# A change to a kernel

A Trainium2 kernel in raw Bass. Each change is traced through the code before it is run; then its result is given, and at the end why.

## The inputs

From the reference program:

~~~python
kernel_name = 'mk_conv_preact_d2_conv_nhwc256_80073b'
_drawn_inputs = setup_inputs
def setup_inputs(seed: int = 0):
    np.random.seed(seed)
    _w = jnp.asarray
    def _rec_inputs():
        import jax
        import jax.numpy as jnp
        _gk = jax.random.key(seed)
        x = -0.000125 + 0.9999 * jax.random.normal(jax.random.fold_in(_gk, 1), (8, 128, 128, 256), jnp.float32)
        return x
    x = _rec_inputs()
    def _L0_conv_setup():
        import jax, jax.numpy as jnp
        import numpy as np
        B, H, W, C = (8, 128, 128, 256)
        key = jax.random.key(seed)
        k1, k2 = jax.random.split(key)
        x = jax.random.normal(k1, (B, H, W, C), dtype=jnp.float32)
        gamma = jax.random.normal(k2, (), dtype=jnp.float32)
        return {'x': x, 'gamma': gamma}
    _L0_conv_all = _L0_conv_setup()
    _L0_conv_in = {k: v for k, v in _L0_conv_all.items() if k in ('gamma', )}
    del _L0_conv_all
    def _L1_conv_setup():
        import jax, jax.numpy as jnp
        import numpy as np
        B, H, W, C = (32, 64, 64, 256)
        CROP = 48
        ITER_N = 5
        def _conv2d_same(y, w, b):
            out = jax.lax.conv_general_dilated(y, w, window_strides=(1, 1), padding='SAME', dimension_numbers=('NHWC', 'HWIO', 'NHWC'))
            return out + b
        key = jax.random.key(seed)
        k0, k1, k2 = jax.random.split(key, 3)
        x = jax.random.normal(k0, (B, H, W, C), dtype=jnp.float32)
        w1 = jax.random.normal(k1, (3, 3, C, C), dtype=jnp.float32) * 0.02
        b1 = jnp.zeros((C,), dtype=jnp.float32)
        w2 = jax.random.normal(k2, (3, 3, C, C), dtype=jnp.float32) * 0.02
        b2 = jnp.zeros((C,), dtype=jnp.float32)
        return {'x': x, 'w1': w1, 'b1': b1, 'w2': w2, 'b2': b2}
    _L1_conv_all = _L1_conv_setup()
    _L1_conv_in = {k: v for k, v in _L1_conv_all.items() if k in ('w1', 'b1', 'w2', 'b2', )}
    del _L1_conv_all
    return {
        "x": x,
        "L0_conv_gamma": _L0_conv_in["gamma"],
        "L1_conv_w1": _L1_conv_in["w1"],
        "L1_conv_b1": _L1_conv_in["b1"],
        "L1_conv_w2": _L1_conv_in["w2"],
        "L1_conv_b2": _L1_conv_in["b2"],
    }
def setup_inputs(seed=0):
    import zlib
    import numpy as np
    out = dict(_drawn_inputs(seed))
    spreads = {'L1_conv_b1': (0.0, 0.8), 'L1_conv_b2': (0.0, 0.3)}
    factors = {'L1_conv_w1': 200.0, 'L1_conv_w2': 8.0}
    for name, (base, spread) in spreads.items():
        noise = np.random.default_rng([zlib.crc32(name.encode()), seed]).standard_normal(out[name].shape)
        drawn = base * np.exp(spread * noise) if base else spread * noise
        out[name] = jnp.asarray(drawn.astype(out[name].dtype))
    for name, factor in factors.items():
        out[name] = (out[name] * factor).astype(out[name].dtype)
    return out
~~~

## The kernel

This version passes the check below. Parts that the changes do not touch are left out, as marked.

~~~python
import concourse.bass as bass
from concourse import mybir
from contextlib import ExitStack
f32 = mybir.dt.float32
f16 = mybir.dt.float16
ALU = mybir.AluOpType
ACT = mybir.ActivationFunctionType
AX = mybir.AxisListType
B, H, W_, C = 8, 128, 128, 256
N = H * W_
P = 128
KB = C // P
GN = C // 32
CROP = 48
CR0 = (H - CROP) // 2
M = CROP * CROP
NJ = M // C
NS_ITER = 5
EPS = 1e-5
CT = 8
CHUNKS = N // (P * CT)
AG = 4
XA = 4
CYC_A = CHUNKS // XA
GPC = XA * CT // AG
AG_PER_CHUNK = CT // AG
HL = 4
H_AHEAD, L_AHEAD = HL - 1, HL - 2
POOL_ALONE, POOL_BESIDE = (0, 1, 3, 4, 6), (0, 1, 2, 3, 4, 5, 6, 7)
DVE_ALONE, DVE_BESIDE = (tuple(q for q in range(GPC) if q not in pool) for pool in (POOL_ALONE, POOL_BESIDE))
XC = 4
CG = CT // 2
FIRST_LOADS = (3, 5, 7, 9)
CROP_LOADS = (11, 13)
GRAN = CHUNKS * CG
GCYC = XC * CG
TB = 2
HT = 4
OB = 2
AHEAD = 2
CW = 2 * CROP
CTILES = M // CW
UPX = 3 * CW
UNITS = M // UPX
UROWS = UPX // NJ
CROPMM = [(jj, m) for jj in range((NJ + 1) // 2) for m in range(KB)]
FIRST = [("gram", 0), ("sums", 2), ("assemble", 1), ("mirror", 1)] + [("crop", 1)] * UNITS + [
    ("means", 1), ("stats", 2), ("rows", 1), ("outer", 1), ("scores", 1), ("maxima", 1), ("exp", 1), ("softmax", 1), ("scale", 1),
    ("matrix", 1), ("split", 1), ("weights", 3), ("squares", 3), ("stats1", 3)] + [("crop_product", 1)] * len(CROPMM) + [
    ("cov", 2)]
FIRST[0] = ("gram", GRAN - sum(c for _, c in FIRST))
SECOND = [("cov_assemble", 1), ("cov_mirror", 1), ("trace", 2), ("normal", 1)] + [("zy", 1), ("tyz", 1)] * (NS_ITER - 2) + [
    ("zv", 2), ("w1", 1), ("alpha", 2), ("gate", 0)]
NAMES = [name for name, _ in FIRST + SECOND]
STEADY = [(c, 0) for _, c in FIRST] + [(0, a) for _, a in SECOND]
A_IN_STEADY = sum(a for _, a in STEADY)
assert A_IN_STEADY % GPC == 0, A_IN_STEADY
A_AT = {"crop": 4, "means": 1, "rows": 1, "maxima": 1, "softmax": 1, "weights": 2, "squares": 1, "stats1": 1,
        "crop_product": 4, "cov": 1, "cov_assemble": 1, "cov_mirror": 1, "trace": 1, "normal": 1,
        "zy": 3, "tyz": 3, "zv": 2, "w1": 1, "alpha": 1, "gate": 1}
def spread(totals):
    plan = []
    for i, name in enumerate(NAMES):
        n, seen, total = NAMES.count(name), NAMES[:i].count(name), totals.get(name, 0)
        plan.append(total * (seen + 1) // n - total * seen // n)
    return plan
OPENING = [(0, a) for a in spread(A_AT)]
assert sum(a for _, a in OPENING) == CYC_A * GPC
LAST = [1] * (len(SECOND) - 1) + [0]
CLOSING = [(c - sum(LAST) * (name == "gram"), 0) for name, c in FIRST] + [(c, 0) for c in LAST]
assert all(min(counts) >= 0 for counts in STEADY + CLOSING)
DVE_LINKS = 45
A_CYCLES_BESIDE = A_IN_STEADY // GPC
def adds_before(b, alone, beside):
    steady = A_CYCLES_BESIDE * beside + (CYC_A - A_CYCLES_BESIDE) * alone + 1
    first_two = CYC_A * (alone + beside) + 2
    if isinstance(b, int) and b < 2:
        return b * (CYC_A * alone + 1)
    return b * steady + (first_two - 2 * steady)
def adds_in_cycle(b, i, alone, beside):
    before = adds_before(b, alone, beside) + i * alone
    return before if isinstance(b, int) and b == 0 else before + A_CYCLES_BESIDE * (beside - alone)
def gsums_before(i, j=0):
    n = sum(1 if jj == 0 else min(2, NJ - 2 * jj) for jj, _ in CROPMM[:i])
    return n + j
def filling(plan, c_step, a_step, a_ahead=0):
    at = [0, 0, 0]
    def a_run(g):
        if g + a_ahead < CYC_A * GPC:
            a_step(g + a_ahead)
    def fill(stage):
        assert NAMES[at[0]] == stage, (NAMES[at[0]], stage)
        for kind, step in ((0, c_step), (1, a_run)):
            for _ in range(plan[at[0]][kind]):
                step(at[1 + kind])
                at[1 + kind] += 1
        at[0] += 1
        if at[2] == 0 and at[0] + 1 < len(plan) and plan[at[0] + 1][1] and not any(a for _, a in plan[:at[0] + 1]):
            for first in range(a_ahead):
                a_step(first)
    return fill
def build(nc, x, gamma, w1, b1, w2, b2, out):
    x_chunks = x.rearrange("b h w c -> (b h w) c").rearrange("(n p t) c -> n p (t c)", p=P, t=CT)
    out_chunks = out.rearrange("b h w c -> (b h w) c").rearrange("(n p t) c -> n p (t c)", p=P, t=CT)
    x_crop = x[:, CR0:CR0 + CROP, CR0:CR0 + CROP, :].rearrange("b (t r) w c -> b r w t c", r=2)
    tap = [w[1, 1, :, :].rearrange("(k p) n -> p k n", p=P) for w in (w1, w2)]
    ctx = ExitStack()
    with ctx:
        def sb(name, shape, dt=f32):
            return ctx.enter_context(nc.sbuf_tensor(name, shape, dt))
        def sem(name):
            return ctx.enter_context(nc.semaphore(name))
        xa = sb("xa", [P, XA, CT * C])
        hl = sb("hl", [P, HL, AG, 2 * C], f16)
        accp = sb("accp", [P, AG * C])
        accd = sb("accd", [P, AG * C])
        xc = sb("xc", [P, XC, CT * C])
        hT = sb("hT", [P, HT, 2, 2, P], f16)
        lT = sb("lT", [P, HT, 2, 2, P], f16)
        ob = sb("ob", [P, OB, CT * C])
        wf = sb("wf", [P, KB, 2, C], f16)
        beta = sb("beta", [P, C])
        gsum = sb("gsum", [P, KB, C])
        xcr = sb("xcr", [CW, CTILES, C])
        xcT = sb("xcT", [P, KB, 2, M], f16)
        ghl = sb("ghl", [P, KB, NJ, 2, C], f16)
        g32 = sb("g32", [P, 2, 2 * C])
        Sx = sb("Sx", [P, KB, C + 2])
        S, rhs2 = Sx[:, :, 0:C], Sx[:, :, C:C + 2]
        Cm = sb("Cm", [P, KB, C])
        V = sb("V", [P, KB, C])
        Wm = sb("Wm", [P, KB, C])
        wsp = sb("wsp", [P, KB, 2, C], f16)
        prod = sb("prod", [P, KB, C])
        e0 = prod[:, :, :].rearrange("p k c -> p (k c)")
        YZ = sb("YZ", [P, KB, 2, C])
        e1 = YZ[:, 0, :, :].rearrange("p a c -> p (a c)")[:, 0:3 * P]
        Tm = V
        dg = g32[:, :, :].rearrange("p a (n c) -> p (a n) c", c=P)[:, 0:3 * KB, :].rearrange("p (n k) c -> p n k c", k=KB)
        ident = sb("ident", [P, P])
        i15 = sb("i15", [P, KB, C])
        onesf = sb("onesf", [P, P])
        zero16 = sb("zero16", [P, 2 * C], f16)
# ... lines 144 to 179 left out
        def bank(name):
            return ctx.enter_context(nc.psum_tensor(name, [P, 512], f32))
        P0, P1, MA, MB = bank("P0"), bank("P1"), bank("MA"), bank("MB")
        TP = [bank(f"TP{i}") for i in range(TB)]
        OP = [bank(f"OP{i}") for i in range(TB)]
        def cov_banks(a_of, c_of):
            return (P0, P1) if c_of is not None else (TP[0], TP[1])
        const_in = sem("const_in")
        const_ok = sem("const_ok")
# ... lines 189 to 205 left out
        e = {n: sem("e_" + n) for n in (
            "gram e0 e1 tdone s01 mirror acc sbc st gst ve r dg rows means expo den wsp_h wsp wdone wT_ps wT proj "
            "st1 gst1 ve1 r1 nb1 cov e0c e1c tdonec s01c mirrorc td sc trps tr sq z0 y0ps y0 "
            "v1 zvps y0c w1ps z2 ez ab dg2 rows2 wfh wf crop_free").split()}
        block = ctx.enter_context(nc.Block())
        @block.sync
        def _(sp):
            def load_a(n4, g, first=False):
                if not first:
                    free = sp.snap(n4 * 2 + 2 * (g + 1))
                    sp.wait_ge(l_done, free)
                    sp.wait_ge(xa_free_pool, free)
                sp.dma_start(xa[:, g % XA, :], x_chunks[n4 + g]).then_inc(xa_in[g % XA], 16)
            def load_cycles(b, lo, hi):
                with sp.Fori(lo, hi) as i:
                    n4 = sp.snap(b * CHUNKS + i * XA)
                    for s in range(XA):
                        load_a(n4, s)
            def load_crop(b, r):
                if not isinstance(b, int) or b > 0:
                    sp.wait_ge(e["crop_free"], b)
                sp.dma_start(xcr[r * CROP:(r + 1) * CROP, :, :], x_crop[b, r]).then_inc(crop_in, 16)
            def load_c(b, c):
                sp.wait_ge(t_done, b * GRAN + (c + 1) * CG)
                sp.dma_start(xc[:, c % XC, :], x_chunks[b * CHUNKS + c]).then_inc(xc_in[c % XC], 16)
            def store(b, c):
                complete = sp.snap(b * (GRAN // 2) + ((c + 1) * CG // 2 + 1))
                sp.wait_ge(even_done, complete)
                sp.wait_ge(odd_done, complete)
                sp.dma_start(out_chunks[b * CHUNKS + c], ob[:, c % OB, :]).then_inc(stored[c % OB], 16)
# ... lines 236 to 244 left out
            load_a(0, 3, first=True)
            load_cycles(0, 1, CYC_A)
            for r in range(2):
                load_crop(0, r)
            load_cycles(1, 0, 1)
            for r in range(2):
                load_crop(1, r)
            load_cycles(1, 1, CYC_A)
            for c in range(XC):
                load_c(0, c)
            with sp.Fori(1, B - 1) as b:
# ... lines 256 to 265 left out
                for s in range(XA):
                    load_a(ba * CHUNKS + 2 * XA, s)
                    load_c(b, s)
                load_cycles(ba, 3, CYC_A)
            for b in (B - 2, B - 1):
                for c in range(CHUNKS):
# ... lines 272 to 279 left out
        def _(pool):
# ... lines 281 to 296 left out
            pool.sem_inc(odd_done, 1)
            def add_group(before, b64, g, sums):
                cyc, q = divmod(g, GPC)
                if q not in sums:
                    return
                k, s = sums.index(q), q // 2
                done = cyc * len(sums) + k + 1
                pool.wait_ge(xa_in[s], b64 + 16 * (cyc + 1))
                pool.wait_ge(accp_done, before + done)
                grp_x = xa[:, s, (q % 2) * AG * C:(q % 2 + 1) * AG * C]
                nc.gpsimd.tensor_tensor(accp[:, :], accp[:, :], grp_x, ALU.add).then_inc(accp_done, 1)
                if k + 1 == len(sums) or sums[k + 1] // 2 != s:
                    pool.wait_ge(accp_done, before + (done + 1))
                    pool.sem_inc(xa_free_pool, AG_PER_CHUNK)
            def cycles(b, lo, hi):
                with pool.Fori(lo, hi) as i:
                    before = pool.snap(adds_in_cycle(b, i, len(POOL_ALONE), len(POOL_BESIDE)))
                    b64 = pool.snap(b * (CYC_A * 16) + i * 16)
                    for q in range(GPC):
                        add_group(before, b64, q, POOL_ALONE)
            def add_beta(h0, g):
                if g % 2 == 0:
                    return
                c, i = divmod(g, CG)
                pool.wait_ge(copied, h0 + (g // 2 + 2))
                dst = ob[:, c % OB, 2 * i * C:(2 * i + 2) * C].rearrange("p (t c) -> p t c", t=2)
                nc.gpsimd.tensor_tensor(dst, dst, beta[:, :].rearrange("p (a c) -> p a c", a=1).broadcast_to([P, 2, C]),
                                        ALU.add).then_inc(odd_done, 1)
            def pass_c(b):
                pool.wait_ge(e["ab"], b + 1)
                with pool.Fori(0, GRAN // GCYC) as i:
                    h0 = pool.snap(b * (GRAN // 2) + i * (GCYC // 2))
                    for g in range(GCYC):
                        add_beta(h0, g)
            def middle(b, n1, plan, c_of=None, a_of=None):
                if c_of is not None:
                    pool.wait_ge(e["ab"], b)
                    h0 = pool.snap(c_of * (GRAN // 2))
                bcm = pool.snap(b * len(CROPMM))
                if a_of is not None:
                    before = pool.snap(adds_before(a_of, len(POOL_ALONE), len(POOL_BESIDE)))
                    b64 = pool.snap(a_of * (CYC_A * 16))
                fill = filling(plan, lambda g: add_beta(h0, g), lambda g: add_group(before, b64, g, POOL_BESIDE))
                for stage in ["gram", "sums", "assemble", "mirror"] + ["crop"] * UNITS:
                    fill(stage)
                pool.wait_ge(e["ve"], n1)
                nc.gpsimd.tensor_tensor(cc[:, 0, :], ve[:, :], nhalf[:, :], ALU.pow).then_inc(e["r"], 1)
                for stage in NAMES[NAMES.index("means"):NAMES.index("squares")]:
                    fill(stage)
                pool.wait_ge(e["ve1"], n1)
                nc.gpsimd.tensor_tensor(r1[:, :], ve[:, :], nhalf[:, :], ALU.pow).then_inc(e["r1"], 1)
                fill("squares")
                fill("stats1")
                for i, (jj, m) in enumerate(CROPMM):
                    pool.wait_ge(g32_done, bcm + (i + 1))
                    gs = gsum[:, m, :]
                    for j in range(min(2, NJ - 2 * jj)):
                        src = g32[:, i % 2, j * C:(j + 1) * C]
                        if jj == 0 and j == 0:
                            nc.gpsimd.tensor_tensor(gs, src, g32[:, i % 2, C:2 * C], ALU.add).then_inc(gs_done, 1)
                        elif jj:
                            pool.wait_ge(gs_done, b * (2 * (NJ - 1)) + gsums_before(i, j))
                            nc.gpsimd.tensor_tensor(gs, gs, src, ALU.add).then_inc(gs_done, 1)
                    fill("crop_product")
                fill("cov")
                fill("cov_assemble")
                fill("cov_mirror")
                pool.wait_ge(e["tr"], n1)
                nc.gpsimd.tensor_tensor(sq[:, :], tr[:, :], half[:, :], ALU.pow).then_inc(e["sq"], 1)
                for stage in NAMES[NAMES.index("trace"):]:
                    fill(stage)
            cycles(0, 0, CYC_A)
            middle(0, 1, OPENING, a_of=1)
            with pool.Fori(1, B - 1) as b:
                ba = pool.snap(b + 1)
                middle(b, ba, STEADY, c_of=pool.snap(b - 1), a_of=ba)
                cycles(ba, A_CYCLES_BESIDE, CYC_A)
            middle(B - 1, B, CLOSING, c_of=B - 2)
            pass_c(B - 1)
        @block.scalar
        def _(act):
            act.sem_inc(gh_done, 2)
            act.sem_inc(copied, 1)
            def split_group(b32, b64, g):
                cyc, q = divmod(g, GPC)
                s = q // 2
                act.wait_ge(xa_in[s], b64 + 16 * (cyc + 1))
                act.wait_ge(hl_free, b32 + (g + 1))
                src = xa[:, s, (q % 2) * AG * C:(q % 2 + 1) * AG * C].rearrange("p (t c) -> p t c", t=AG)
                nc.scalar.activation(hl[:, q % HL, :, 0:C], src, ACT.Copy).then_inc(h_done, 1)
            def cycles(b, lo, hi, ahead):
                def cycle(i, end):
                    b32 = act.snap(b * (CYC_A * GPC) + i * GPC)
                    b64 = act.snap(b * (CYC_A * 16) + i * 16)
                    for q in range(ahead, end):
                        split_group(b32, b64, q)
                with act.Fori(lo, hi - 1) as i:
                    cycle(i, GPC + ahead)
                cycle(hi - 1, GPC)
            def split_t(g0, g):
                act.wait_ge(t_done, g0 + (g + 1 + GCYC))
                act.wait_ge(o_done, g0 + (g + 1))
                nc.scalar.activation(hT[:, g % HT].rearrange("p k t c -> p (k t c)"), TP[g % TB][:, :],
                                     ACT.Copy).then_inc(hT_done, 1)
            def evacuate(g0, s16, g):
                if g % 2 == 0:
                    return
                c, i = divmod(g, CG)
                if i == 1:
                    act.wait_ge(stored[c % OB], s16 + 16 * (c // OB + 1))
                act.wait_ge(o_done, g0 + (g + 1 + HT))
                nc.scalar.activation(ob[:, c % OB, 2 * i * C:(2 * i + 2) * C], OP[g % TB][:, :],
                                     ACT.Copy).then_inc(copied, 1)
            def pass_c(b):
# ... lines 411 to 421 left out
                for g in range(GCYC):
                    if g + AHEAD < GCYC:
                        split_t(g0, g + AHEAD)
                    evacuate(g0, s16, g)
            def middle(b, n1, plan, c_of=None, a_of=None):
                b16 = act.snap(b * 2 * UNITS)
                bcm = act.snap(b * len(CROPMM))
                bns = act.snap(b * (NS_ITER - 2))
                if a_of is not None:
                    b32 = act.snap(a_of * (CYC_A * GPC))
                    b64 = act.snap(a_of * (CYC_A * 16))
                if c_of is not None:
                    g0 = act.snap(c_of * GRAN)
                    s16 = act.snap(c_of * (CHUNKS // OB * 16))
                    for g in range(AHEAD):
                        split_t(g0, g)
                def c_step(g):
                    if g + AHEAD < GRAN:
                        split_t(g0, g + AHEAD)
                    evacuate(g0, s16, g)
                filler = filling(plan, c_step, lambda g: split_group(b32, b64, g), H_AHEAD)
                act.wait_ge(e["gram"], n1)
                if c_of is not None:
                    act.wait_ge(e["ab"], b)
                nc.scalar.activation(e0[:, :], P0[:, :], ACT.Copy).then_inc(e["e0"], 1)
                filler("gram")
                filler("sums")
                filler("assemble")
                act.wait_ge(e["mirror"], n1)
                nc.scalar.activation(S[:, 1, 0:P], MB[:, 384:512], ACT.Copy).then_inc(e["s01"], 1)
                filler("mirror")
                for u in range(UNITS):
                    for k in range(KB):
                        act.wait_ge(crop_t, b16 + (2 * u + k + 1))
                        nc.scalar.activation(
                            xcT[:, k, 0, :].rearrange("p (j c) -> p j c", j=NJ)[:, :, u * UROWS:(u + 1) * UROWS],
                            (MA, MB)[k][:, 0:UPX].rearrange("p (c j) -> p j c", j=NJ), ACT.Copy).then_inc(crop_h, 1)
                    filler("crop")
                for stage in ("means", "stats", "rows", "outer", "scores", "maxima"):
                    filler(stage)
                act.wait_ge(e["expo"], n1)
# ... lines 463 to 465 left out
                last.then_inc(e["den"], 1)
                for stage in ("exp", "softmax", "scale", "matrix"):
                    filler(stage)
                act.wait_ge(e["wdone"], n1)
                nc.scalar.activation(wsp[:, :, 0, :], Wm[:, :, :], ACT.Copy).then_inc(e["wsp_h"], 1)
                filler("split")
                act.wait_ge(e["wT_ps"], n1)
                nc.scalar.activation(prod[:, :, :].rearrange("p k c -> p (k c)"), cov_banks(a_of, c_of)[1][:, :],
                                     ACT.Copy).then_inc(e["wT"], 1)
                filler("weights")
                filler("squares")
                filler("stats1")
                act.wait_ge(e["nb1"], n1)
                for i, (jj, m) in enumerate(CROPMM):
                    n = min(2, NJ - 2 * jj) * C
                    act.wait_ge(cm_done, bcm + (i + 1))
                    act.wait_ge(ghl_done, bcm + (i + 1))
                    if i >= 2:
                        act.wait_ge(gs_done, b * (2 * (NJ - 1)) + gsums_before(i - 1))
                    nc.scalar.activation(g32[:, i % 2, 0:n], (MA, MB)[m][:, 0:n], ACT.Identity,
                                         bias=nb1[:, m:m + 1], scale=r1[:, m:m + 1]).then_inc(g32_done, 1)
                    nc.scalar.activation(ghl[:, m, 2 * jj:2 * jj + n // C, 0, :],
                                         (MA, MB)[m][:, 0:n].rearrange("p (j c) -> p j c", c=C), ACT.Identity,
                                         bias=nb1[:, m:m + 1], scale=r1[:, m:m + 1]).then_inc(gh_done, 1)
                    filler("crop_product")
                act.wait_ge(e["cov"], n1)
                nc.scalar.activation(e0[:, :], cov_banks(a_of, c_of)[0][:, :], ACT.Copy).then_inc(e["e0c"], 1)
                filler("cov")
                filler("cov_assemble")
                act.wait_ge(e["mirrorc"], n1)
                nc.scalar.activation(S[:, 1, 0:P], MB[:, 384:512], ACT.Copy).then_inc(e["s01c"], 1)
                filler("cov_mirror")
                filler("trace")
                act.wait_ge(e["y0ps"], n1)
                nc.scalar.activation(YZ[:, :, 0, :], MA[:, :].rearrange("p (k c) -> p k c", k=KB),
                                     ACT.Copy).then_inc(e["y0"], 1)
                filler("normal")
                for i in range(NS_ITER - 2):
                    filler("zy")
                    act.wait_ge(tyz_done, bns + (i + 1))
                    nc.scalar.activation(YZ[:, 0].rearrange("p a c -> p (a c)"), MA[:, :], ACT.Copy).then_inc(yz_act, 1)
                    filler("tyz")
                filler("zv")
                act.wait_ge(e["z2"], n1)
                nc.scalar.activation(ez[:, :], z2[:, :], ACT.Exp, scale=-1.0).then_inc(e["ez"], 1)
                filler("w1")
                filler("alpha")
                act.wait_ge(e["wfh"], n1)
                act.wait_ge(o_done, b * GRAN + HT)
                nc.scalar.activation(wf[:, :, 0, :], prod[:, :, :], ACT.Copy).then_inc(e["wf"], 1)
                filler("gate")
            cycles(0, 0, CYC_A, 0)
            act.wait_ge(w2_ps, 1)
            nc.scalar.activation(gam[:, :], MA[:, 0:1], ACT.Copy).then_inc(w2_ok, 1)
            nc.scalar.activation(w2r[:, :, :].rearrange("p k c -> p (k c)"), MB[:, :], ACT.Copy).then_inc(w2_ok, 1)
            middle(0, 1, OPENING, a_of=1)
            with act.Fori(1, B - 1) as b:
                ba = act.snap(b + 1)
                middle(b, ba, STEADY, c_of=act.snap(b - 1), a_of=ba)
                cycles(ba, A_CYCLES_BESIDE, CYC_A, H_AHEAD)
            middle(B - 1, B, CLOSING, c_of=B - 2)
            pass_c(B - 1)
        @block.vector
        def _(dve):
# ... lines 530 to 543 left out
            def clear_sums():
                nc.vector.memset(accp[:, :], 0.0).then_inc(accp_done, 1)
                nc.vector.memset(accd[:, :], 0.0).then_inc(accd_done, 1)
            def split_group(b32, b64, before, g, sums):
                cyc, q = divmod(g, GPC)
                s = q // 2
                done = cyc * len(sums) + sum(z < q for z in sums) + 1
                grp_x = xa[:, s, (q % 2) * AG * C:(q % 2 + 1) * AG * C]
                if q in sums:
                    dve.wait_ge(xa_in[s], b64 + 16 * (cyc + 1))
                    dve.wait_ge(accd_done, before + done)
                    nc.vector.tensor_tensor(accd[:, :], accd[:, :], grp_x, ALU.add).then_inc(accd_done, 1)
                dve.wait_ge(h_done, b32 + (g + 1))
                nc.vector.tensor_tensor(hl[:, q % HL, :, C:2 * C], grp_x.rearrange("p (t c) -> p t c", t=AG),
                                        hl[:, q % HL, :, 0:C], ALU.subtract).then_inc(l_done, 1)
            def cycles(b, lo, hi, ahead):
                def cycle(i, end):
                    b32 = dve.snap(b * (CYC_A * GPC) + i * GPC)
                    b64 = dve.snap(b * (CYC_A * 16) + i * 16)
                    before = dve.snap(adds_in_cycle(b, i, len(DVE_ALONE), len(DVE_BESIDE)))
                    for q in range(ahead, end):
                        split_group(b32, b64, before, q, DVE_ALONE)
                with dve.Fori(lo, hi - 1) as i:
                    cycle(i, GPC + ahead)
                cycle(hi - 1, GPC)
            def split_t(g0, g):
                dve.wait_ge(hT_done, g0 + (g + 1))
                sub = nc.vector.tensor_tensor(lT[:, g % HT].rearrange("p k t c -> p (k t c)"), TP[g % TB][:, :],
                                              hT[:, g % HT].rearrange("p k t c -> p (k t c)"), ALU.subtract)
                sub.then_inc(lT_done, 1)
            def evacuate(g0, s16, g):
                if g % 2:
                    return
                c, i = divmod(g, CG)
                if i == 0:
                    dve.wait_ge(stored[c % OB], s16 + 16 * (c // OB + 1))
                dve.wait_ge(o_done, g0 + (g + 1 + HT))
                dst = ob[:, c % OB, 2 * i * C:(2 * i + 2) * C].rearrange("p (t c) -> p t c", t=2)
                nc.vector.tensor_tensor(dst, OP[g % TB][:, :].rearrange("p (t c) -> p t c", t=2),
                                        beta[:, :].rearrange("p (a c) -> p a c", a=1).broadcast_to([P, 2, C]),
                                        ALU.add).then_inc(even_done, 1)
            def pass_c(b):
# ... lines 586 to 597 left out
                for g in range(GCYC):
                    if g + AHEAD < GCYC:
                        split_t(g0, g + AHEAD)
                    evacuate(g0, s16, g)
            def middle(b, n1, plan, c_of=None, a_of=None):
                if a_of is not None:
                    b32 = dve.snap(a_of * (CYC_A * GPC))
                    b64 = dve.snap(a_of * (CYC_A * 16))
                    before = dve.snap(adds_before(a_of, len(DVE_ALONE), len(DVE_BESIDE)))
                    before_alone = dve.snap(adds_in_cycle(a_of, 0, len(DVE_ALONE), len(DVE_BESIDE)))
                if c_of is not None:
                    dve.wait_ge(e["ab"], b)
                    g0 = dve.snap(c_of * GRAN)
# ... lines 611 to 613 left out
                def c_step(g):
                    if g + AHEAD < GRAN:
                        split_t(g0, g + AHEAD)
                    evacuate(g0, s16, g)
                def a_step(g):
                    if g < sum(a for _, a in plan):
                        split_group(b32, b64, before, g, DVE_BESIDE)
                    else:
                        split_group(b32, b64, before_alone, g, DVE_ALONE)
                filler = filling(plan, c_step, a_step, L_AHEAD)
                b16 = dve.snap(b * 2 * UNITS)
                bcm = dve.snap(b * len(CROPMM))
                bns = dve.snap(b * (NS_ITER - 2))
                b0 = dve.snap(b * DVE_LINKS)
                links = [0]
                def link(ins):
                    links[0] += 1
                    ins.then_inc(dve_link, 1)
                    dve.wait_ge(dve_link, b0 + links[0])
                tt, ts, stt = nc.vector.tensor_tensor, nc.vector.tensor_scalar, nc.vector.scalar_tensor_tensor
                cp = nc.vector.tensor_copy
                def diag(dst, ps, junk=0):
                    for k in range(KB):
                        last = nc.vector.tensor_tensor_reduce(out=Tm[:, k, junk:junk + P], in0=ps[k], in1=ident[:, :], scale=1.0,
                                                              scalar=0.0, op0=ALU.mult, op1=ALU.add,
                                                              accum_out=dst[:, k:k + 1])
                    return last
                def row_products(dst, row, matrix, junk):
                    return nc.vector.tensor_tensor_reduce(out=junk, in0=row, in1=matrix, scale=1.0, scalar=0.0,
                                                          op0=ALU.mult, op1=ALU.add, accum_out=dst)
                def stationary(cols):
                    return tt(dg[:, 2], onesf[:, :].rearrange("p (a c) -> p a c", a=1).broadcast_to([P, KB, P]),
                              cols.rearrange("p (n a) -> p n a", a=1).broadcast_to([P, KB, P]), ALU.mult)
                def diagonals(cols, n):
                    return tt(dg[:, 0:n].rearrange("p n k c -> p (n k) c"),
                              ident[:, :].rearrange("p (a c) -> p a c", a=1).broadcast_to([P, n * KB, P]),
                              cols.rearrange("p (n a) -> p n a", a=1).broadcast_to([P, n * KB, P]), ALU.mult)
                def assemble(e0n, tn, dn):
                    dve.wait_ge(e[e0n], n1)
                    tt(S[:, 0, :], e0[:, 0:C], e0[:, C:2 * C], ALU.add)
                    link(tt(S[:, 1, P:C], e1[:, 0:P], e1[:, 2 * P:3 * P], ALU.add))
                    dve.wait_ge(e[tn], n1)
                    tt(S[:, 0, :], S[:, 0, :], MB[:, 0:C], ALU.add)
                    tt(S[:, 1, P:C], S[:, 1, P:C], MB[:, C:3 * P], ALU.add).then_inc(e[dn], 1)
                dve.wait_ge(e["gram"], n1)
                cp(e1[:, :], P1[:, 0:3 * P]).then_inc(e["e1"], 1)
                dve.wait_ge(accp_done, adds_before(n1, len(POOL_ALONE), len(POOL_BESIDE)))
                dve.wait_ge(accd_done, adds_before(n1, len(DVE_ALONE), len(DVE_BESIDE)))
                link(tt(accd[:, :], accd[:, :], accp[:, :], ALU.add))
                filler("gram")
                link(tt(accd[:, 0:2 * C], accd[:, 0:2 * C], accd[:, 2 * C:4 * C], ALU.add))
                tt(accd[:, 0:C], accd[:, 0:C], accd[:, C:2 * C], ALU.add).then_inc(e["acc"], 1)
                filler("sums")
                dve.wait_ge(e["e1"], n1)
                assemble("e0", "tdone", "st")
                filler("assemble")
                dve.wait_ge(e["sbc"], n1)
                dve.wait_ge(e["st"], n1)
# ... lines 672 to 675 left out
                cp(rhs2[:, :, 1], st[:, 0:2])
                if a_of is not None:
                    clear_sums()
                filler("mirror")
                for u in range(UNITS):
                    for k in range(KB):
                        dve.wait_ge(crop_h, b16 + (2 * u + k + 1))
                        cols = slice(u * UROWS, (u + 1) * UROWS)
                        tt(xcT[:, k, 1, :].rearrange("p (j c) -> p j c", j=NJ)[:, :, cols],
                           (MA, MB)[k][:, 0:UPX].rearrange("p (c j) -> p j c", j=NJ),
                           xcT[:, k, 0, :].rearrange("p (j c) -> p j c", j=NJ)[:, :, cols],
                           ALU.subtract).then_inc(crop_l, 1)
                    filler("crop")
                dve.wait_ge(e["means"], n1)
                link(cp(gst[:, :], MA[:, 256:260]))
                link(tt(tmp[:, :], gst[:, 0:2], gst[:, 0:2], ALU.mult))
# ... lines 692 to 696 left out
                link(stt(out=cc[:, 2, :], in0=gst[:, 0:2], scalar=-float(N), in1=st[:, 0:2], op0=ALU.mult, op1=ALU.add))
                filler("means")
                dve.wait_ge(e["r"], n1)
                diagonals(cc[:, :, :].rearrange("p n k -> p (n k)"), 3).then_inc(e["dg"], 1)
                filler("stats")
                dve.wait_ge(e["rows"], n1)
                dve.wait_ge(e["s01"], n1)
                for k in range(KB):
                    last = stt(out=Cm[:, k, :], in0=MB[:, C:2 * C], scalar=ncc[:, 0, k:k + 1], in1=S[:, k, :],
                               op0=ALU.mult, op1=ALU.add)
                link(last)
                filler("rows")
                for k in range(KB):
                    last = stt(out=Cm[:, k, :], in0=MA[:, 0:C], scalar=ncc[:, 1, k:k + 1], in1=Cm[:, k, :],
                               op0=ALU.mult, op1=ALU.add)
                link(last)
                filler("outer")
                for k in range(KB):
                    last = stt(out=Cm[:, k, :], in0=Cm[:, k, :], scalar=cc[:, 0, k:k + 1], in1=MB[:, 0:C],
                               op0=ALU.mult, op1=ALU.mult)
                link(last)
                filler("scores")
                link(nc.vector.reduce_max(tmp[:, :], Cm[:, :, :], AX.X))
                ts(nmx[:, :], tmp[:, :], -1.0, None, ALU.mult).then_inc(e["expo"], 1)
                filler("maxima")
                filler("exp")
                dve.wait_ge(e["den"], n1)
                link(nc.vector.reciprocal(tmp[:, :], den[:, :]))
# ... lines 725 to 727 left out
                link(last)
                filler("softmax")
                for k in range(KB):
                    dv = V[:, k, k * P:(k + 1) * P]
                    last = stt(out=dv, in0=ident[:, :], scalar=cc[:, 0, k:k + 1], in1=dv, op0=ALU.mult, op1=ALU.add)
                link(last)
                filler("scale")
                link(cp(Wm[:, :, :], V[:, :, :]))
                for k in range(KB):
                    dw = Wm[:, k, k * P:(k + 1) * P]
                    last = tt(dw, dw, ident[:, :], ALU.add)
                last.then_inc(e["wdone"], 1)
                filler("matrix")
                filler("split")
                dve.wait_ge(e["wsp_h"], n1)
                tt(wsp[:, :, 1, :], Wm[:, :, :], wsp[:, :, 0, :], ALU.subtract).then_inc(e["wsp"], 1)
# ... lines 744 to 755 left out
                stt(out=st1[:, 2:4], in0=sqs[:, :], scalar=1.0 / N, in1=tmp[:, :], op0=ALU.mult,
                    op1=ALU.add).then_inc(e["st1"], 1)
                filler("weights")
                dve.wait_ge(e["gst1"], n1)
                link(cp(gst1[:, :], MA[:, 256:260]))
# ... lines 761 to 763 left out
                link(tt(acol[:, :], bcol[:, :], gst1[:, 0:2], ALU.subtract))
                filler("squares")
                dve.wait_ge(e["r1"], n1)
                tt(nb1[:, :], acol[:, :], r1[:, :], ALU.mult).then_inc(e["nb1"], 1)
                filler("stats1")
                for i, (jj, m) in enumerate(CROPMM):
                    nj = min(2, NJ - 2 * jj)
                    src = g32[:, i % 2, 0:nj * C].rearrange("p (j c) -> p j c", j=nj)
                    dve.wait_ge(g32_done, bcm + (i + 1))
                    dve.wait_ge(gh_done, bcm + (i + 1 + 2))
                    tt(ghl[:, m, 2 * jj:2 * jj + nj, 1, :], src, ghl[:, m, 2 * jj:2 * jj + nj, 0, :],
                       ALU.subtract).then_inc(ghl_done, 1)
                    filler("crop_product")
                dve.wait_ge(e["cov"], n1)
                cp(e1[:, :], cov_banks(a_of, c_of)[1][:, 0:3 * P]).then_inc(e["e1c"], 1)
                link(diag(sc, [MA[:, k * P:(k + 1) * P] for k in range(KB)]))
                link(ts(nsc[:, :], sc[:, :], -1.0 / M, None, ALU.mult))
                filler("cov")
                dve.wait_ge(e["e1c"], n1)
                assemble("e0c", "tdonec", "sc")
                filler("cov_assemble")
                dve.wait_ge(e["s01c"], n1)
                dve.wait_ge(e["sc"], n1)
# ... lines 787 to 790 left out
                diag(td, [S[:, k, k * P:(k + 1) * P] for k in range(KB)]).then_inc(e["td"], 1)
                filler("cov_mirror")
                dve.wait_ge(e["trps"], n1)
                link(nc.vector.reduce_sum(tr[:, :], MA[:, 256:258], AX.X))
# ... lines 795 to 797 left out
                stt(out=YZ[:, :, 1, :], in0=Cm[:, :, :], scalar=-0.5, in1=i15[:, :, :], op0=ALU.mult,
                    op1=ALU.add).then_inc(e["z0"], 1)
                filler("trace")
                filler("normal")
                for i in range(NS_ITER - 2):
                    dve.wait_ge(zy_done, bns + (i + 1))
                    stt(out=Tm[:, :, :], in0=MB[:, :].rearrange("p (k c) -> p k c", k=KB), scalar=-0.5,
                        in1=i15[:, :, :], op0=ALU.mult, op1=ALU.add).then_inc(t_ready, 1)
                    filler("zy")
                    dve.wait_ge(tyz_done, bns + (i + 1))
                    cp(YZ[:, 1].rearrange("p a c -> p (a c)"), MB[:, :]).then_inc(yz_dve, 1)
                    if i < NS_ITER - 3:
                        filler("tyz")
                dve.wait_ge(yz_act, bns + (NS_ITER - 2))
                dve.wait_ge(yz_dve, bns + (NS_ITER - 2))
                link(nc.vector.reduce_sum(v1[:, :], YZ[:, :, 0, :], AX.X))
                stationary(v1[:, :]).then_inc(e["v1"], 1)
                filler("tyz")
                dve.wait_ge(e["zvps"], n1)
                for k in range(KB):
# ... lines 818 to 822 left out
                stationary(tmp[:, :]).then_inc(e["y0c"], 1)
                filler("zv")
                dve.wait_ge(e["w1ps"], n1)
                link(tt(Tm[:, 0, :], MA[:, 0:C], b1r[:, :], ALU.add))
# ... lines 827 to 830 left out
                tt(z2[:, :], tmp[:, :], b2c[:, :], ALU.add).then_inc(e["z2"], 1)
                filler("w1")
                dve.wait_ge(e["ez"], n1)
                link(ts(tmp[:, :], ez[:, :], 1.0, None, ALU.add))
# ... lines 835 to 840 left out
                diagonals(ab[:, :, :].rearrange("p n k -> p (n k)"), 2).then_inc(e["dg2"], 1)
                filler("alpha")
                dve.wait_ge(e["rows2"], n1)
                tt(prod[:, :, :], Wm[:, :, :], MB[:, 0:C].rearrange("p (a c) -> p a c", a=1).broadcast_to([P, KB, C]),
# ... lines 845 to 849 left out
                tt(wf[:, :, 1, :], prod[:, :, :], wf[:, :, 0, :], ALU.subtract).then_inc(e["ab"], 1)
                filler("gate")
                assert links[0] == DVE_LINKS, links[0]
            clear_sums()
            cycles(0, 0, CYC_A, 0)
            dve.wait_ge(const_in, 4 * 16)
            dve.wait_ge(w2_ok, 2)
            middle(0, 1, OPENING, a_of=1)
            with dve.Fori(1, B - 1) as b:
                ba = dve.snap(b + 1)
                middle(b, ba, STEADY, c_of=dve.snap(b - 1), a_of=ba)
                cycles(ba, A_CYCLES_BESIDE, CYC_A, L_AHEAD)
            middle(B - 1, B, CLOSING, c_of=B - 2)
            pass_c(B - 1)
        @block.tensor
        def _(pe):
# ... lines 866 to 870 left out
            def transposed(ps, src):
                for m in range(KB):
                    for k in range(KB):
                        last = nc.tensor.transpose(ps[:, (KB * m + k) * P:(KB * m + k + 1) * P],
                                                   src[:, k, m * P:(m + 1) * P], ident[:, :])
                return last
            def zero(ps, n, first, last):
                return mm(ps[:, 0:n], zero16[:, 0:P], zero16[:, 0:n], start=first, stop=last)
            def open_gram():
                zero(P0, 2 * C, True, False)
                zero(P1, 3 * P, True, False)
            def close_gram():
                zero(P0, 2 * C, False, True)
                zero(P1, 3 * P, False, True).then_inc(e["gram"], 1)
            def gram_group(b32, g):
                pe.wait_ge(l_done, b32 + (g + 1 + AG_PER_CHUNK * XA))
                for t in range(AG):
                    h = hl[:, g % HL, t, :]
                    mm(P0[:, :], h[:, 0:P], h, start=False, stop=False)
                    last = mm(P1[:, 0:3 * P], h[:, P:C], h[:, P:2 * C], start=False, stop=False)
                last.then_inc(hl_free, 1)
            def cycles(b, lo, hi):
                with pe.Fori(lo, hi) as i:
                    b32 = pe.snap(b * (CYC_A * GPC) + i * GPC)
                    for q in range(GPC):
                        gram_group(b32, q)
            def transposes(g0, c16, g):
                c, i = divmod(g, CG)
                if i == 0:
                    pe.wait_ge(xc_in[c % XC], c16 + 16 * (c // XC + 1))
                pe.wait_ge(lT_done, g0 + (g + 1))
                for k in range(KB):
                    for t in range(2):
                        src = xc[:, c % XC, (2 * i + t) * C + k * P:(2 * i + t) * C + (k + 1) * P]
                        last = nc.tensor.transpose(TP[g % TB][:, (2 * k + t) * P:(2 * k + t + 1) * P], src, ident[:, :])
                last.then_inc(t_done, 1)
            def products(g0, h0, g):
                pe.wait_ge(lT_done, g0 + (g + 1 + TB))
                pe.wait_ge(copied if g % 2 else even_done, h0 + (g // 2 + 1))
                for t in range(2):
                    o = OP[g % TB][:, t * C:(t + 1) * C]
                    terms = [(a, k, w) for k in range(KB) for a, w in ((hT, 0), (hT, 1), (lT, 0))]
                    for n, (a, k, w) in enumerate(terms):
                        last = mm(o, a[:, g % HT, k, t, :], wf[:, k, w, :], start=(n == 0), stop=(n + 1 == len(terms)))
                last.then_inc(o_done, 1)
            def c_ready(n1):
                pe.wait_ge(e["ab"], n1)
# ... lines 918 to 936 left out
            def mat(dst, lhs, rhs, w=C):
                for m in range(KB):
                    for k in range(KB):
                        last = mm(dst(m), lhs(k)[:, m * P:(m + 1) * P], rhs(k), start=(k == 0), stop=(k == KB - 1))
                return last
            def mirror(e0n, e1n, tn, sn, mn, n1, filler, stage, between):
                tr = nc.tensor.transpose
                pe.wait_ge(e[e0n], n1)
                pe.wait_ge(e[e1n], n1)
                tr(MB[:, 0:P], e0[:, C:C + P], ident[:, :])
                tr(MB[:, P:2 * P], e1[:, P:2 * P], ident[:, :])
                tr(MB[:, 2 * P:3 * P], e1[:, 2 * P:3 * P], ident[:, :]).then_inc(e[tn], 1)
                between()
                filler(stage)
                pe.wait_ge(e[sn], n1)
                tr(MB[:, 3 * P:4 * P], S[:, 0, P:C], ident[:, :]).then_inc(e[mn], 1)
            def middle(b, n1, plan, c_of=None, a_of=None):
                if a_of is not None:
                    b32 = pe.snap(a_of * (CYC_A * GPC))
# ... lines 956 to 962 left out
                def c_step(g):
                    if g + AHEAD < GRAN:
                        transposes(g0, c16, g + AHEAD)
                    products(g0, h0, g)
                def a_step(g):
                    if g == 0:
                        pe.wait_ge(e["e0"], n1)
                        pe.wait_ge(e["e1"], n1)
                        open_gram()
                    gram_group(b32, g)
# ... lines 973 to 978 left out
                def channel_sums():
                    pe.wait_ge(e["acc"], n1)
                    mm(MA[:, 0:C], onesf[:, :], accd[:, 0:C], start=True, stop=True).then_inc(e["sbc"], 1)
# ... lines 982 to 986 left out
                for u in range(UNITS):
# ... lines 988 to 993 left out
                    filler("crop")
                pe.wait_ge(crop_l, b16 + (2 * UNITS + 2))
                pe.sem_inc(e["crop_free"], 1)
                pe.wait_ge(e["gst"], n1)
                mm(MA[:, C:C + 4], grp[:, :], st1[:, :], start=True, stop=True).then_inc(e["means"], 1)
                filler("means")
                filler("stats")
                pe.wait_ge(e["dg"], n1)
                mm(MB[:, :], onesf[:, :], dg[:, 0:2].rearrange("p n k c -> p (n k c)"), start=True, stop=True)
                mm(MA[:, 0:C], onesf[:, :], dg[:, 2].rearrange("p k c -> p (k c)"), start=True,
                   stop=True).then_inc(e["rows"], 1)
                for stage in NAMES[NAMES.index("rows"):NAMES.index("weights")]:
                    filler(stage)
# ... lines 1007 to 1016 left out
                for i, (jj, m) in enumerate(CROPMM):
# ... lines 1018 to 1024 left out
                    filler("crop_product")
                pe.wait_ge(ghl_done, bcm + (len(CROPMM) + 2))
                pe.wait_ge(gh_done, bcm + (len(CROPMM) + 2))
                q0, q1 = cov_banks(a_of, c_of)
                pe.wait_ge(e["wT"], n1)
# ... lines 1030 to 1036 left out
                for k in range(KB):
                    last = mm(MA[:, 0:C], onesf[:, :], gsum[:, k, :], start=(k == 0), stop=(k == KB - 1))
                last.then_inc(e["cov"], 1)
                filler("cov")
                mirror("e0c", "e1c", "tdonec", "sc", "mirrorc", n1, filler, "cov_assemble", lambda: None)
# ... lines 1042 to 1090 left out
_INS = ["x", "L0_conv_gamma", "L1_conv_w1", "L1_conv_b1", "L1_conv_w2", "L1_conv_b2"]
def kernel(**inputs):
# ... lines 1093 to 1098 left out
    for name in _INS:
# ... lines 1100 to 1103 left out
        args.append(nc.dram_tensor(f"in_{name}", a.shape, _mybir.dt.from_np(a.dtype), kind="ExternalInput").ap())
    args.append(nc.dram_tensor("out_0", (B, H, W_, C), f32, kind="ExternalOutput").ap())
# ... lines 1106 to 1109 left out
~~~

## The check

Each version is built for the chip and then run in the instruction-level simulator with its race detector on. The run must end, and the outputs must be finite and agree with the reference within bounds. A version can fail by a data race, a semaphore race, a deadlock, NaN or inf, wrong values, a read of memory that it has not written, or a refusal by the build. The simulator fills memory that was never written with NaN and refuses most reads of bytes that still belong to an earlier tile.

## Change 1, to the kernel above

~~~diff
--- before.py
+++ after.py
@@ -44,31 +44,36 @@
 UNITS = M // UPX
 UROWS = UPX // NJ
 CROPMM = [(jj, m) for jj in range((NJ + 1) // 2) for m in range(KB)]
-FIRST = [("gram", 0), ("sums", 2), ("assemble", 1), ("mirror", 1)] + [("crop", 1)] * UNITS + [
-    ("means", 1), ("stats", 2), ("rows", 1), ("outer", 1), ("scores", 1), ("maxima", 1), ("exp", 1), ("softmax", 1), ("scale", 1),
-    ("matrix", 1), ("split", 1), ("weights", 3), ("squares", 3), ("stats1", 3)] + [("crop_product", 1)] * len(CROPMM) + [
-    ("cov", 2)]
-FIRST[0] = ("gram", GRAN - sum(c for _, c in FIRST))
-SECOND = [("cov_assemble", 1), ("cov_mirror", 1), ("trace", 2), ("normal", 1)] + [("zy", 1), ("tyz", 1)] * (NS_ITER - 2) + [
-    ("zv", 2), ("w1", 1), ("alpha", 2), ("gate", 0)]
-NAMES = [name for name, _ in FIRST + SECOND]
-STEADY = [(c, 0) for _, c in FIRST] + [(0, a) for _, a in SECOND]
-A_IN_STEADY = sum(a for _, a in STEADY)
-assert A_IN_STEADY % GPC == 0, A_IN_STEADY
-A_AT = {"crop": 4, "means": 1, "rows": 1, "maxima": 1, "softmax": 1, "weights": 2, "squares": 1, "stats1": 1,
-        "crop_product": 4, "cov": 1, "cov_assemble": 1, "cov_mirror": 1, "trace": 1, "normal": 1,
-        "zy": 3, "tyz": 3, "zv": 2, "w1": 1, "alpha": 1, "gate": 1}
+FIRST = ["gram", "sums", "assemble", "mirror"] + ["crop"] * UNITS + [
+    "means", "stats", "rows", "outer", "scores", "maxima", "exp", "softmax", "scale", "matrix", "split", "weights", "squares",
+    "stats1"] + ["crop_product"] * len(CROPMM) + ["cov"]
+SECOND = ["cov_assemble", "cov_mirror", "trace", "normal"] + ["zy", "tyz"] * (NS_ITER - 2) + ["zv", "w1", "alpha", "gate"]
+NAMES = FIRST + SECOND
+STEADY_C = {"sums": 2, "assemble": 1, "mirror": 1, "crop": UNITS, "means": 1, "stats": 2, "rows": 1, "outer": 1, "scores": 1,
+            "maxima": 1, "exp": 1, "softmax": 1, "scale": 1, "matrix": 1, "split": 1, "weights": 3, "squares": 3,
+            "stats1": 3, "crop_product": len(CROPMM), "cov": 2}
+STEADY_A = {"cov_assemble": 1, "cov_mirror": 1, "trace": 2, "normal": 1, "zy": 3, "tyz": 3, "zv": 2, "w1": 1, "alpha": 2}
+OPENING_A = {"assemble": 1, "mirror": 1, "crop": 4, "means": 1, "rows": 1, "maxima": 1, "softmax": 1, "weights": 2, "squares": 1,
+             "stats1": 1, "crop_product": 3, "cov_assemble": 1, "cov_mirror": 1, "trace": 1, "normal": 1, "zy": 3, "tyz": 3,
+             "zv": 2, "w1": 1, "alpha": 1, "gate": 1}
+CLOSING_C = {"sums": 2, "assemble": 1, "mirror": 1, "crop": UNITS, "means": 1, "stats": 2, "rows": 1, "outer": 1, "scores": 1,
+             "maxima": 1, "exp": 1, "softmax": 1, "scale": 1, "matrix": 1, "split": 1, "weights": 3, "squares": 3,
+             "stats1": 3, "crop_product": len(CROPMM), "cov": 2, "cov_assemble": 1, "cov_mirror": 1, "trace": 1,
+             "normal": 1, "zy": 3, "tyz": 3, "zv": 1, "w1": 1, "alpha": 1}
 def spread(totals):
     plan = []
     for i, name in enumerate(NAMES):
         n, seen, total = NAMES.count(name), NAMES[:i].count(name), totals.get(name, 0)
         plan.append(total * (seen + 1) // n - total * seen // n)
     return plan
-OPENING = [(0, a) for a in spread(A_AT)]
-assert sum(a for _, a in OPENING) == CYC_A * GPC
-LAST = [1] * (len(SECOND) - 1) + [0]
-CLOSING = [(c - sum(LAST) * (name == "gram"), 0) for name, c in FIRST] + [(c, 0) for c in LAST]
-assert all(min(counts) >= 0 for counts in STEADY + CLOSING)
+def all_of_c(totals):
+    assert "gram" not in totals and sum(totals.values()) <= GRAN
+    return spread({"gram": GRAN - sum(totals.values()), **totals})
+STEADY = list(zip(all_of_c(STEADY_C), spread(STEADY_A)))
+OPENING = [(0, a) for a in spread(OPENING_A)]
+CLOSING = [(c, 0) for c in all_of_c(CLOSING_C)]
+A_IN_STEADY = sum(STEADY_A.values())
+assert A_IN_STEADY % GPC == 0 and sum(OPENING_A.values()) == CYC_A * GPC
 DVE_LINKS = 45
 A_CYCLES_BESIDE = A_IN_STEADY // GPC
 def adds_before(b, alone, beside):
@@ -85,6 +90,8 @@
     return n + j
 def filling(plan, c_step, a_step, a_ahead=0):
     at = [0, 0, 0]
+    first_a = next((i for i, (_, a) in enumerate(plan) if a), -1)
+    assert first_a != 0 and first_a != 1
     def a_run(g):
         if g + a_ahead < CYC_A * GPC:
             a_step(g + a_ahead)
@@ -95,7 +102,7 @@
                 step(at[1 + kind])
                 at[1 + kind] += 1
         at[0] += 1
-        if at[2] == 0 and at[0] + 1 < len(plan) and plan[at[0] + 1][1] and not any(a for _, a in plan[:at[0] + 1]):
+        if at[0] == first_a - 1:
             for first in range(a_ahead):
                 a_step(first)
     return fill
~~~

### Trace

1. The diff in order.
 (a) `FIRST`/`SECOND` become name lists, and `NAMES` is their concatenation.
 (b) `STEADY_C`, `STEADY_A`, `OPENING_A` and `CLOSING_C` replace the counts and `A_AT`. They steer which `hl`, `xa`, `accp`, P0 and P1 work runs in which stage.
 (c) `all_of_c` fills the remainder into "gram"; STEADY, OPENING, CLOSING and the asserts are rebuilt.
 (d) `filling` computes `first_a` and asserts that it is neither 0 nor 1.
 (e) The look-ahead groups start when `at[0] == first_a - 1`.

2. Constants: CHUNKS = 16, CG = 4, GRAN = 64, GPC = 8, CYC_A = 4 (32 A groups per image), NJ = 9, UNITS = 8, len(CROPMM) = 10. Old FIRST without gram: 12 through crop, means and stats 15, nine single stages 24, weights/squares/stats1 33, products 43, cov 45; gram 19. `STEADY_C` holds the same counts. `spread` puts 8 over 8 crops and 10 over 10 products, one each, so gram is 19 again.

3. `STEADY_A`: 1+1+2+1+3+3+2+1+2 = 16, with zy and tyz one each per trip. This equals the old plan, so A_IN_STEADY = 16 and A_CYCLES_BESIDE = 2. CLOSING's second half is 13, so gram is 64 - 45 - 13 = 6, as `c - sum(LAST)` gave. STEADY and CLOSING are identical stage by stage.

4. `OPENING_A`: assemble 1, mirror 1, crop 4 (6), means, rows, maxima, softmax (10), weights 2, squares, stats1 (14), crop_product 3 (17), four singles (21), zy 3, tyz 3 (27), zv 2, w1, alpha, gate (32). The assert on 32 holds. The placement really changes: A groups begin at index 2 instead of at the second crop, index 5.

5. Trigger: the old test fires when `plan[at[0]+1]` is the first entry with A work, that is `at[0]+1 == first_a`. The new test is the same. OPENING: first_a = 2, so it fires after "gram". STEADY: first_a is cov_assemble's index, fired after the last crop_product. CLOSING: first_a = -1, and at[0] never equals -2. The asserts pass.

6. Question: does image 1's first sum get added before `accp` is cleared? The vector engine runs `clear_sums()` only after `filler("assemble")`, while gpsimd now reaches `add_group` for group 0 in that stage. `before = adds_before(1, 5, 8)` is 1*(4*5+1) = 21, and the wait is `accp_done >= 22`. Image 0 gives one clear plus 20 adds = 21. Only the clear supplies 22, so gpsimd stands until the memset is complete. The earlier vector read waits for 21 and precedes the memset in program order with the linked wait.

7. Question: does the vector engine add into `accd` early, or block itself? `a_step` has g < 32 always in OPENING, so sums = DVE_BESIDE, which is empty because POOL_BESIDE holds all eight. No `accd` add and no `accd_done` wait appears. `accd` is still read by `channel_sums` under `acc`, and the vector engine waits on `sbc` before clearing. Nothing new touches it.

8. Question: do the early look-ahead splits overwrite live `hl` slots? Scalar runs groups 0, 1, 2 after "gram" with b32 = 32, waiting hl_free >= 33, 34, 35. The initial credit is in left-out lines; with HL = 4 the wait g+1 means that group g-4 is released. Image 0 supplies 32 releases, total 36. Assemble's group 3 waits 36 and is met by image 0. The vector groups 0, 1 follow h_done 33, 34, which scalar gives before any later chain wait.

9. Question: can TensorE open P0/P1 before their evacuation? In `mirror`, e0 and e1 are awaited, then `filler("assemble")` runs `a_step(0)`, which again waits e0 and e1 before `open_gram()`. Scalar copies P0 into e0 and the vector engine copies P1 into e1 before those increments. `cov_banks` with c_of None gives TP0/TP1, so P0/P1 hold only image 1's gram afterwards in the printed lines. The zero matmuls with start=True clear each bank's bits and later matmuls accumulate. MA and MB are separate banks.

10. Question: can the stage order form a cycle at mirror? Scalar's mirror stage handles group 4 and waits hl_free 37, meaning TensorE's group 0. That group runs in `filler("assemble")`, before TensorE waits `st` and emits `mirror`; scalar waits `mirror` first. Group 0 needs l_done for group 0, already issued in the vector look-ahead. The vector assemble stage takes group 2, whose h is done. No cycle. The first crops hold 0, 1, 0, 1, ... groups; scalar group 5 at the second crop needs TensorE group 1, in "mirror", whose l came from the look-ahead.

11. Question: does scalar now run past the loaded chunks before `crop_free`? Sync issues `load_cycles(1, 0, 1)`, giving groups 0 to 7, and then `load_crop(1, r)`, which waits crop_free >= 1, before cycle 1. Scalar's sequence is 0-2, 3 (assemble), 4 (mirror), then 5, 6, 7, 8 at crops 2, 4, 6, 8. Group 8 waits `xa_in[0]` for 64+32 = 96, a load queued behind `crop_free`. This dependency now comes at crop 8.

12. Following it: at crop 8 scalar issued both crop_h increments before its filler. The vector engine then does both crop_l increments; its filler takes group 7, whose h was made at crop 6. TensorE's filler takes group 5, whose l was made at vector crop 4. It then waits crop_l and increments `crop_free`, needing nothing from scalar group 8. Sync loads the crop and then chunk 20, waiting for 2*20+2 = 42 on l_done and xa_free_pool. Taking the 8 initial credits that these counts imply, that means 34 groups: image 1's groups 0 and 1. Gpsimd did them in assemble and mirror, before its `ve` wait. Scalar resumes. It stalls but does not hang.

13. Later cycles: scalar leads gpsimd by three groups, and a slot is reused after eight. Group 16 needs gpsimd through 9, which precedes it by four groups of lead. The last groups are guarded by `g + a_ahead < 32`. The final fill is complete at gate: 32 steps on each engine, so every count entering the b = 1 loop is unchanged.

14. Left-out parts hold TensorE's early fillers and the initial credits; no guess is made about them. `link` counts are untouched by fillers, so DVE_LINKS stays 45. No buffer grows.

15. Forecast: two plans are unchanged and the trigger is equivalent. The riskiest new access is gpsimd's add into `accp` ahead of the clear, closed by `pool.wait_ge(accp_done, before + done)` at 22; the group 8 load behind `crop_free` also resolves. A pass is expected.

Verdict before the run: it passes the check (chance of passing: 90 in 100).

### Result

The version passed the check.

## Why change 1 passed

A near version deadlocked:

~~~text
DeadlockException: Deadlock detected!
simulate(): machine quiescent with 42 timeline(s) still parked — deadlock:
  core 0 I-136: parked on SemWait { wait: SyncWait { sync_type: semaphore, id: 197, ant_name: Some("e_crop_free"), wait_mode: sem_ge_imm, wait_value: Some(1), wait_reg: None }, receive_overhead_ns: 0 }
  core 0 I-1729: parked on SemWait { wait: SyncWait { sync_type: semaphore, id: 149, ant_name: Some("e_mirror"), wait_mode: sem_ge_imm, wait_value: Some(1), wait_reg: None }, receive_overhead_ns: 8 }
[cut]
~~~

From that version to this one:

~~~diff
--- before.py
+++ after.py
@@ -103,5 +103,5 @@
                 at[1 + kind] += 1
         at[0] += 1
-        if at[0] == first_a - 2:
+        if at[0] == first_a - 1:
             for first in range(a_ahead):
                 a_step(first)
~~~

The most breakable place is the look-ahead trigger, because `OPENING_A` now gives "assemble" a group, so `first_a` = 2 in OPENING. `if at[0] == first_a - 1:` fires at `at[0]` = 1, after "gram": scalar splits groups 0, 1, 2 and the vector engine groups 0, 1. After that, `a_step(g + a_ahead)` continues at 3 and 2.

The near version tests `first_a - 2`, which is 0. `at[0]` has already been incremented to at least 1, so the opening look-ahead never runs. Scalar's first image-1 split is then group 3, raising `h_done` only from 32 to 33. The vector engine starts at group 2 and waits for 35. TensorE's group 0, in `filler("assemble")`, waits for `l_done` at 32 + 1 + 8 = 41, while credits and image 0 give 40 (the 8 credits are inferred from the wait offsets). TensorE therefore never reaches the transpose that increments `mirror`.

The message fits: a wait on `e_mirror` for 1 is parked, likely scalar's, and one on `e_crop_free` for 1, likely sync's in `load_crop(1, 0)`. The other parked waits are cut.

The deciding rule comes from the code: a continuation that starts at `a_ahead` needs the first `a_ahead` groups issued beforehand. The new assert excludes `first_a` 0 and 1, where `first_a - 1` could not fire either.

On a chip. No chip run of this version is shown, and a pass in the simulator leaves that open.

The trace in hindsight. The forecast was right. Step 5 decided it: the trigger fires after "gram" in OPENING, after the last crop_product in STEADY and never in CLOSING. Steps 8 and 10 show what those early groups feed, including `hl_free` 37. The plan totals 19, 16, 6 and 32, the `accp_done` count 22, the `xa_in[0]` value 96 and the load wait 42 all recount. Steps 8 and 12 took the initial credits from the wait offsets, and steps 9 and 10 relied on TensorE lines partly left out; the pass settles those doubts for the simulator, along with the stall behind `crop_free` in steps 11 and 12.

To carry over. When a plan moves the first look-ahead work earlier, run the trigger by hand with the counter as it stands after its increment. Check that it fires once in every plan whose continuation skips those groups, and follow the first wait that depends on them.
